# A change to a kernel

A Trainium2 kernel in raw Bass. Each change is traced through the code before it is run; then its result is given, and at the end why.

## The inputs

The reference program's inputs, by name, type and shape:

~~~text
L0_attn_x: float32 [8, 256, 128]
L0_attn_norm_w: float32 [128]
L0_attn_in_proj_w: float32 [772, 128]
L0_attn_conv_w: float32 [256, 4]
L0_attn_conv_b: float32 [256]
L0_attn_A_log: float32 [4]
L0_attn_D: float32 [4]
L0_attn_dt_bias: float32 [4]
L0_attn_out_proj_w: float32 [128, 256]
L0_ffn_norm_gamma: float32 [128]
L0_ffn_slot_norm_gamma: float32 [128]
L0_ffn_slot_embeds: float32 [8, 64, 128]
L0_ffn_w1: float32 [8, 128, 512]
L0_ffn_b1: float32 [8, 512]
L0_ffn_w2: float32 [8, 512, 128]
L0_ffn_b2: float32 [8, 128]
L0_c: float32 [8, 128]
L0_wmod: float32 [128, 768]
~~~

## The kernel

This version passes the check below. Parts that the changes do not touch are left out, as marked.

~~~python
import concourse.bass as bass
from concourse import mybir
from contextlib import ExitStack
def kernel_body(
    nc: bass.Bass,
    x: bass.AP,
    norm_w: bass.AP,
    in_proj_w: bass.AP,
    conv_w: bass.AP,
    conv_b: bass.AP,
    A_log: bass.AP,
    D: bass.AP,
# ... lines 13 to 24 left out
):
# ... lines 26 to 28 left out
    AX = mybir.AxisListType
    B, L, DM = x.shape
    H = A_log.shape[0]
    DI = out_proj_w.shape[1]
    HD = DI // H
    TAPS = conv_w.shape[1]
    E, S, _ = slot_embeds.shape
    HID = w1.shape[2]
    P = 128
    CT = DI // P
    NT = L // P
    SL = E * S
    MT = SL // P
    HC = HID // P
    BP = 2
    TP = BP * NT
    W = BP * L
# ... lines 46 to 54 left out
    with ctx:
# ... lines 56 to 58 left out
        def sem(name, count=1):
            per_pass[name] = count
            return name, [ctx.enter_context(nc.semaphore(f"{name}_{j}")) for j in range(2)]
        def wait(eng, s, j, it, k=None):
            name, sems = s
            n = per_pass[name]
            eng.wait_ge(sems[j], it * n + (n if k is None else k))
# ... lines 66 to 73 left out
        neg_half = sb("neg_half", [P, TP])
# ... lines 75 to 83 left out
        spare = as_loaded[:, (ROW_BLOCKS + 7 + MT + CT) * P:(ROW_BLOCKS + 7 + MT + 2 * CT + 2 * BP * CT) * P]
        spare = spare.rearrange("p (n k d) -> p n k d", k=CT, d=P)
        diag_d = spare[:, 0, :, :]
        wo_gated = [spare[:, 1 + BP * j:1 + BP * (j + 1), :, :] for j in range(2)]
        dt_nat = sb("dt_nat", [H, P])
# ... lines 89 to 95 left out
        blk = sb("blk", [P, 2, H])
        dtb_row = sb("dtb_row", [P, H])
        expA_row = sb("expA_row", [P, H])
        expA_t = sb("expA_t", [P, H])
        RB1, RB2 = 0, E * HC
# ... lines 101 to 103 left out
        VR = RSG + 1
        vec_nat = sb("vec_nat", [VR, P])
        vecT = sb("vecT", [P, VR])
# ... lines 107 to 113 left out
        slotsT = sb("slotsT", [P, E, B, S])
# ... lines 115 to 118 left out
        xin = two("xin", [P, TP, P])
        bst = two("bst", [P, TP, 6])
        mv = two("mv", [P, TP, 2])
        root = two("root", [P, TP])
        ms = two("ms", [P, TP])
        hh = two("hh", [P, TP, P])
        basis = two("basis", [P, TP, P])
        mods_bc = two("mods_bc", [P, BP, 5, P])
        xntok = two("xntok", [P, TP, P])
# ... lines 128 to 133 left out
        dv = two("dv", [P, 8, TP * H])
        Q = two("Q", [P, TP, P], bf16)
        ksm = two("ksm", [P, W], bf16)
        rsm = two("rsm", [P, H, W], bf16)
        gm = two("gm", [P, BP, 3, P])
        seg_e = two("seg_e", [P, 3, 512])
        seg_m = two("seg_m", [P, 3, 512])
        xn2tok = two("xn2tok", [P, TP, P + 1])
        rshift = two("rshift", [P, NT], bf16)
        cshift = two("cshift", [P, MT], bf16)
        rcs = two("rcs", [P, MT])
        lt_sb = [t[:, 0:NT, :] for t in seg_e]
        e_disp = [t[:, 0:NT, :] for t in seg_m]
        dtx = [t[:, :, :].rearrange("p k t -> p (k t)").rearrange("p (t c) -> p t c", t=TP) for t in xcT]
        xn2T = CTr
        slots = [t[:, :].rearrange("p (m d) -> p m d", m=MT) for t in BT]
        bank = [ctx.enter_context(nc.psum_tensor(f"bank{i}", [P, 512], fp32)) for i in range(8)]
        s_c, s_vec, s_wmod, s_wmod_b, s_w, s_dt, s_wo, s_se, s_small = [
            ctx.enter_context(nc.semaphore(n))
            for n in ("s_c", "s_vec", "s_wmod", "s_wmod_b", "s_w", "s_dt", "s_wo", "s_se", "s_small")]
        s_pool = ctx.enter_context(nc.semaphore("s_pool"))
        s_pe0 = ctx.enter_context(nc.semaphore("s_pe0"))
        s_dve0 = ctx.enter_context(nc.semaphore("s_dve0"))
        s_act0 = ctx.enter_context(nc.semaphore("s_act0"))
        s_ready = ctx.enter_context(nc.semaphore("s_ready"))
        s_mod = ctx.enter_context(nc.semaphore("s_mod"))
        s_eo_ones = ctx.enter_context(nc.semaphore("s_eo_ones"))
        x_in = sem("x_in", 16)
# ... lines 162 to 168 stand in the diff
        xnT_ps = sem("xnT_ps")
        xnT_done = sem("xnT_done")
        pool_own = sem("pool_own", 17)
        proj_ps = sem("proj_ps", 5)
        z_ps = sem("z_ps", 2)
        nabs_done = sem("nabs_done")
        edt_done = sem("edt_done")
        rec_done = sem("rec_done")
        xbc_done = sem("xbc_done", 4)
        conv_done = sem("conv_done", 2)
        silu_done = sem("silu_done", 4)
        w_done = sem("w_done")
        cum_ps = sem("cum_ps")
        parts_done = sem("parts_done")
        parts_ps = sem("parts_ps")
        ksm_done = sem("ksm_done")
        rsm_in = sem("rsm_in", 16)
        g_ps = sem("g_ps", 2)
        g_done = sem("g_done", 2)
        xht_ps = sem("xht_ps", 2)
        dtx_done = sem("dtx_done", 2)
        seg_ps = sem("seg_ps", 6)
        seg_done = sem("seg_done", 6)
        m_done = sem("m_done", 6)
        y_ps = sem("y_ps", 2)
        yg_done = sem("yg_done", 2)
# ... lines 195 to 201 stand in the diff
        xn2T_ps = sem("xn2T_ps", 2)
        xn2T_done = sem("xn2T_done", 2)
        lt_ps = sem("lt_ps", 4)
        lt_done = sem("lt_done", 4)
        rshift_done = sem("rshift_done", 2)
        ls_ps = sem("ls_ps", 4)
        cshift_done = sem("cshift_done", 2)
        shift_ps = sem("shift_ps", 8)
        disp_done = sem("disp_done", 4)
        comb_done = sem("comb_done", 4)
        slots_ps = sem("slots_ps", 4)
        slots_done = sem("slots_done", 2)
# ... lines 214 to 219 left out
        w2_sb = two("w2_sb", [P, HC, P])
        act_h = [zsT[0], zsT[1]], [xcT[0], xcT[1]]
        gate_bc = seg_e[0][:, 0:2, :].rearrange("p a (b d) -> p (a b) d", d=P)
        b2_bc = seg_e[0][:, 2, :].rearrange("p (m d) -> p m d", d=P)
        AHEAD, AHEAD_B = 2, B // 2
        w1_ahead = [t[:, :, :].rearrange("p t d -> p (t d)") for t in xntok]
        pre = [t[:, :, :].rearrange("p t d -> p (t d)") for t in xin], [t[:, :] for t in xnT]
        w1_ahead_in = sem("w1_ahead_in", 16)
        pre_ps = sem("pre_ps", HC // 2)
        pre_done = sem("pre_done", HC // 2)
        w1_in = sem("w1_in", 16)
        w2_in = sem("w2_in", 16)
        hid_ps = sem("hid_ps", HC)
        gelu_done = sem("gelu_done", HC)
# ... lines 234 to 243 left out
        PASSES = B // (2 * BP)
        EARLY = B - BP
        VV, NABS, EDT, U, U2, PP, DTH, WD = range(8)
        U4 = NABS
        POOL_VAR1, POOL_MS1, POOL_DT, POOL_BASIS, POOL_VAR, POOL_MS = 1, 2, 2, 13, 14, 16
        N_VEC, N_SMALL = 16 * 6, 16 * (3 + H)
# ... lines 250 to 272 left out
        def tile_cols(t, n=P):
            return slice(t * n, t * n + n)
        block = ctx.enter_context(nc.Block())
        @block.sync
        def _(sp):
            x_v = x.rearrange("b (n p) d -> p (b n) d", p=P)
            out_v = out.rearrange("b (n p) d -> p (b n) d", p=P)
            def load_x(j, it):
                sp.dma_start(xin[j][:, :, :], x_v[:, bass.ds(it * 2 * TP + j * TP, TP), :]).then_inc(x_in[1][j], 16)
# ... lines 282 to 288 left out
            sp.dma_start(dtb_row[:, :],
                         dt_bias.rearrange("(o h) -> o h", o=1).broadcast_to((P, H))).then_inc(s_small, 16)
            sp.dma_start(expA_row[:, :],
                         A_log.rearrange("(o h) -> o h", o=1).broadcast_to((P, H))).then_inc(s_small, 16)
            for h in range(H):
                sp.dma_start(d_col[(h % 2) * HD:(h % 2 + 1) * HD, h // 2:h // 2 + 1],
                             D[h:h + 1].rearrange("(o h) -> o h", o=1).broadcast_to((HD, 1))).then_inc(s_small, 16)
            sp.dma_start(se_nat[:, :, :],
                         slot_embeds.rearrange("(n a) s d -> (a s) n d", a=P // S)).then_inc(s_se, 16)
            sp.dma_start(wo_nat[:, :], out_proj_w).then_inc(s_wo, 16)
            def load_mods(j, it):
                m0 = 2 if it == 0 else 0
                for bi in range(BP):
                    sp.dma_start(mods_bc[j][:, bi, m0:5, :].rearrange("p m d -> p (m d)"),
                                 mod_dram[bass.ds(it * 2 * BP + (j * BP + bi), 1), m0 * P:5 * P].broadcast_to((P, (5 - m0) * P))
# ... lines 304 to 314 left out
            def next_mods(j, it):
                if it == 0:
                    return
                wait_before(sp, h2_done, j, it)
                load_mods(j, it)
            def send_parts(j, it):
# ... lines 321 to 324 left out
                sp.dma_start(rsm[j][0:3, :, :], ksm[j][PART_ROW:PART_ROW + 3 * H, :]).then_inc(rsm_in[1][j], 16)
# ... lines 326 to 329 left out
            def load_w2(j, it):
                sp.dma_start(w2_sb[j][:, :, :],
                             w2[bass.ds(it * 2 + j, 1), :, :].rearrange("o (c p) d -> p (o c) d", p=P)
                             ).then_inc(w2_in[1][j], 16)
            for j in range(2):
                wait(sp, xnT_ps, j, PASSES - 1)
                sp.dma_start(w1_ahead[j], w1[AHEAD + j:AHEAD + j + 1, :, :].rearrange("o d h -> d (o h)")
# ... lines 337 to 344 left out
            for e in range(2):
                sp.dma_start(b2_bc[e * S:(e + 1) * S, :, :],
                             b2.rearrange("(o m e) d -> o e m d", o=1, e=2)[:, e, :, :].broadcast_to((S, MT, P))
                             ).then_inc(s_rows_bc, 16)
            for it in range(E // 2 - 1):
                for j in range(2):
                    wait(sp, hid_ps, j, it)
# ... lines 352 to 364 left out
        def _(pool):
# ... lines 366 to 373 left out
            for j in range(2):
                nc.gpsimd.memset(Q[j][:, :, 0:3], -1.0).then_inc(s_pool, 1)
                nc.gpsimd.memset(Q[j][:, :, 3:P], 0.0).then_inc(s_pool, 1)
                nc.gpsimd.memset(xn2tok[j][:, :, P:P + 1], 1.0).then_inc(s_pool, 1)
            pool.wait_ge(s_pool, 11)
            nc.gpsimd.tensor_copy(ident_b[:, :], ident[:, :]).then_inc(s_pool, 1)
            nc.gpsimd.tensor_single_scalar(neg_ident[:, :], ident[:, :], -1.0, ALU.mult).then_inc(s_pool, 1)
            nc.gpsimd.affine_select(out=future[:, :], in_=future[:, :], compare_op=ALU.is_ge, fill=-1e30, base=0,
                                    pattern=[[1, P]], channel_multiplier=-1).then_inc(s_pool, 1)
            nc.gpsimd.tensor_tensor(blk[:, 0, :], ident[:, PART_ROW:PART_ROW + H],
                                    ident[:, PART_ROW + H:PART_ROW + 2 * H], ALU.add).then_inc(s_pool, 1)
            pool.wait_ge(s_pool, 15)
            nc.gpsimd.tensor_tensor(blk[:, 1, :], blk[:, 0, :],
                                    ident[:, PART_ROW + 2 * H:PART_ROW + 3 * H], ALU.add).then_inc(s_pool, 1)
# ... lines 388 to 392 left out
            def inverse_root(kind, done, at, ready, src, k, tiles):
                def visit(j, it):
                    wait(pool, done, j, it, k)
                    nc.gpsimd.tensor_scalar(root[j][:, tiles], src(j)[:, tiles],
                                            (LN_EPS, RMS_EPS, NORM_FLOOR ** 2 / DM)[kind], None,
                                            ALU.max if kind == 2 else ALU.add).then_inc(pool_own[1][j], 1)
                    wait(pool, pool_own, j, it, at)
                    nc.gpsimd.tensor_tensor(root[j][:, tiles], root[j][:, tiles], neg_half[:, tiles], ALU.pow
                                            ).then_inc(ready[1][j], 1)
# ... lines 402 to 404 left out
            def ms_root(bi):
                return inverse_root(2, ms2_done, POOL_MS + bi, ms_root_done, mean_squares, bi + 1, of_batch(bi))
            def add_basis(j, it):
                wait(pool, h_done, j, it)
                wait(pool, mods_in, j, it)
                for bi in range(BP):
                    t = slice(bi * NT, (bi + 1) * NT)
                    q = nc.gpsimd.tensor_tensor(basis[j][:, t, :], hh[j][:, t, :],
                                                mods_bc[j][:, bi, 2, :].unsqueeze(1).broadcast_to((P, NT, P)), ALU.mult)
                q.then_inc(pool_own[1][j], 1)
                wait(pool, pool_own, j, it, POOL_BASIS)
                nc.gpsimd.tensor_tensor(basis[j][:, :, :], basis[j][:, :, :], xin[j][:, :, :], ALU.add
# ... lines 417 to 419 left out
            def gate_weights(j, it):
# ... lines 421 to 423 left out
                for bi in range(BP):
                    q = nc.gpsimd.tensor_tensor(wo_gated[j][:, bi, :, :], woT[:, :, :],
                                                mods_bc[j][:, bi, 2, :].unsqueeze(1).broadcast_to((P, CT, P)), ALU.mult)
                q.then_inc(basis_done[1][j], 1)
            def softplus(j, it):
                d = dv[j]
# ... lines 430 to 432 left out
                nc.gpsimd.tensor_tensor(d[:, U, :], d[:, U, :], d[:, EDT, :], ALU.mult).then_inc(pool_own[1][j], 1)
                wait(pool, pool_own, j, it, POOL_DT + 2)
                nc.gpsimd.tensor_tensor(d[:, U2, :], d[:, U, :], d[:, U, :], ALU.mult).then_inc(pool_own[1][j], 1)
                wait(pool, pool_own, j, it, POOL_DT + 3)
                nc.gpsimd.tensor_tensor(d[:, U4, :], d[:, U2, :], d[:, U2, :], ALU.mult)
                for k, to in ((0, DTH), (2, EDT), (4, PP)):
                    q = nc.gpsimd.tensor_scalar(d[:, to, :], d[:, U2, :], 2.0 * ATANH[k + 1], 2.0 * ATANH[k],
                                                ALU.mult, ALU.add)
                q.then_inc(pool_own[1][j], 1)
                wait(pool, pool_own, j, it, POOL_DT + 4)
                nc.gpsimd.tensor_tensor(d[:, PP, :], d[:, PP, :], d[:, U4, :], ALU.mult).then_inc(pool_own[1][j], 1)
                wait(pool, pool_own, j, it, POOL_DT + 5)
                nc.gpsimd.tensor_tensor(d[:, PP, :], d[:, PP, :], d[:, EDT, :], ALU.add).then_inc(pool_own[1][j], 1)
                wait(pool, pool_own, j, it, POOL_DT + 6)
                nc.gpsimd.tensor_tensor(d[:, PP, :], d[:, PP, :], d[:, U4, :], ALU.mult).then_inc(pool_own[1][j], 1)
                wait(pool, pool_own, j, it, POOL_DT + 7)
                nc.gpsimd.tensor_tensor(d[:, PP, :], d[:, PP, :], d[:, DTH, :], ALU.add).then_inc(pool_own[1][j], 1)
                wait(pool, pool_own, j, it, POOL_DT + 8)
                nc.gpsimd.tensor_tensor(d[:, PP, :], d[:, PP, :], d[:, U, :], ALU.mult).then_inc(pool_own[1][j], 1)
                wait(pool, pool_own, j, it, POOL_DT + 9)
                nc.gpsimd.tensor_tensor(d[:, DTH, :], d[:, PP, :], d[:, VV, :], ALU.add).then_inc(pool_own[1][j], 1)
# ... lines 454 to 456 left out
                nc.gpsimd.tensor_tensor(d[:, WD, :].rearrange("p (t h) -> p t h", h=H),
                                        d[:, DTH, :].rearrange("p (t h) -> p t h", h=H),
                                        expA_t[:, :].unsqueeze(1).broadcast_to((P, TP, H)), ALU.mult
                                        ).then_inc(w_done[1][j], 1)
            var_root1 = inverse_root(0, var_done, POOL_VAR1, root_done, variances, 1, slice(0, TP))
            ms_root1 = inverse_root(1, ms_done, POOL_MS1, root_done, mean_squares, 1, slice(0, TP))
# ... lines 463 to 470 left out
        def _(pe):
# ... lines 472 to 480 left out
            def first_mods(j):
                o = bank[5 + j][:, :].rearrange("p (b m d) -> p b m d", b=BP, m=2)
                for bi in range(BP):
                    b = j * BP + bi
                    nc.tensor.matmul(o[:, bi, :, :].rearrange("p m d -> p (m d)"), cs[:, b:b + 1].broadcast_to((P, P)),
                                     wmod_sb[:, 0:2 * P], start=bi == 0, stop=False, skip_group_check=True)
                nc.tensor.matmul(o[:, :, 1, :], one.broadcast_to((P, P)), one.unsqueeze(1).broadcast_to((P, BP, P)),
# ... lines 488 to 490 left out
            for n in range(ROW_BLOCKS):
                q = nc.tensor.transpose(bank[1 + n // 4][:, tile_cols(n % 4)], w_nat[:, n, :], ident[:, :])
            pe.wait_ge(s_dt, 16)
            nc.tensor.transpose(bank[2][:, 2 * P:2 * P + H], dt_nat[:, :], ident[0:H, 0:H]).then_inc(s_pe0, 1)
# ... lines 495 to 503 left out
            def t_wo():
                pe.wait_ge(s_dve0, DVE_ROWS)
                pe.wait_ge(s_wo, 16)
                for k in range(CT):
                    q = nc.tensor.transpose(bank[7][:, tile_cols(k)], wo_nat[:, tile_cols(k)], ident[:, :])
                q.then_inc(s_pe0, 1)
            def t_slot_embeds():
                pe.wait_ge(s_act0, ACT_SE_UNIT)
                for m in range(MT):
                    q = nc.tensor.transpose(bank[4][:, tile_cols(m)], se_nat[:, m, :], ident[:, :])
                q.then_inc(s_pe0, 1)
            pe.wait_ge(s_pool, POOL_ALL)
            def t_xn(j, it):
# ... lines 517 to 520 left out
                for t in range(TP):
                    q = nc.tensor.transpose(bank[4 * j + 3][:, tile_cols(t)], xntok[j][:, t, 0:P], ident[:, :])
                q.then_inc(xnT_ps[1][j], 1)
            def t_xn2(bi):
                def visit(j, it):
                    wait(pe, xn2_done, j, it, bi + 1)
                    for n in range(NT):
                        q = nc.tensor.transpose(bank[4 * j + bi][:, L + n * P:L + (n + 1) * P],
                                                xn2tok[j][:, bi * NT + n, 0:P], ident[:, :])
                    q.then_inc(xn2T_ps[1][j], 1)
                return visit
            def project1(j, it):
# ... lines 533 to 536 left out
                for t in range(TP):
                    q = mm(b3[:, t * H:(t + 1) * H], xnT[j][:, tile_cols(t)], winT[:, DT0:ROWS])
# ... lines 539 to 552 left out
            def scores(j, it):
                wait(pe, xbc_done, j, it)
                for bi in range(BP):
# ... lines 556 to 560 left out
            def running_sums(j, it):
# ... lines 562 to 564 left out
                mm(o[:, 0:TP * H], causal[:, :], dv[j][:, WD, :], stop=False)
                w4 = dv[j][:, WD, :].rearrange("p (b n h) -> p b n h", b=BP, n=NT)
                o4 = o[:, 0:TP * H].rearrange("p (b n h) -> p b n h", b=BP, n=NT)
                mm(o4[:, :, 1, :], ones_sq[:, :], w4[:, :, 0, :], start=False).then_inc(cum_ps[1][j], 1)
            def part_rows(j, it):
                wait(pe, parts_done, j, it)
                o = bank[4 * j + 2][:, :].bitcast(bf16)
                for t in range(TP):
                    q = nc.tensor.transpose(o[:, tile_cols(t)], Q[j][:, t, :], ident_b[:, :])
                q.then_inc(parts_ps[1][j], 1)
            def t_xh(j, it):
                for bi in range(BP):
                    wait(pe, g_done, j, it, bi + 1)
                    wait(pe, silu_done, j, it, 4)
                    for n in range(NT):
                        for k in range(CT):
                            t = bi * NT + n
                            q = nc.tensor.transpose(bank[4 * j + bi][:, tile_cols(n * CT + k)],
                                                    xhT[j][:, k, tile_cols(t)], ident[:, :])
                    q.then_inc(xht_ps[1][j], 1)
            def segment(f):
                def visit(j, it):
# ... lines 587 to 600 left out
                    else:
                        mm(o[:, :], ksm[j][:, bi * L + P:bi * L + L],
                           rsm[j][:, :, bi * L + P:(bi + 1) * L], stop=False)
                        mm(o[:, :].rearrange("p (h t) -> p h t", h=H), ident_b[:, :],
                           future[:, :].unsqueeze(1).broadcast_to((P, H, P)), start=False).then_inc(seg_ps[1][j], 1)
                return visit
            def y_of(bi):
                def visit(j, it):
# ... lines 609 to 616 left out
                    for g in range(NT):
                        for h in range(H):
# ... lines 619 to 621 left out
                            else:
                                o, s = o[:, P:L], seg_m[j][:, 2, tile_cols(h)]
# ... lines 624 to 627 left out
            def project_out(bi):
                def visit(j, it):
                    wait(pe, yg_done, j, it, bi + 1)
                    wait(pe, basis_done, j, it)
                    for n in range(NT):
                        t = bi * NT + n
                        for k in range(CT):
                            q = mm(bank[4 * j + bi][:, tile_cols(n)], xhT[j][:, k, tile_cols(t)], wo_gated[j][:, bi, k, :],
# ... lines 636 to 642 left out
            def logits(bi):
                def visit(j, it):
# ... lines 645 to 647 left out
                    else:
                        wait(pe, seg_done, j, it)
                        if it == PASSES - 1:
                            wait(pe, pre_done, j, 0)
                    for n in range(NT):
                        mm(by_token(j, bi, n)[:, :], xn2T[j][:, tile_cols(bi * NT + n)],
                           snT[:, :]).then_inc(lt_ps[1][j], 1)
                return visit
            def t_logits(bi):
                def visit(j, it):
# ... lines 658 to 661 left out
                    wait(pe, lt_done, j, it, 2 * bi + 2)
                    for m in range(MT):
                        o = by_slot(j, bi, m // 2)
                        for n in range(NT):
                            at = (m % 2) * L + n * P
                            q = nc.tensor.matmul(o[:, at:at + P], lt_sb[j][:, n, tile_cols(m)], ident[:, :],
                                                 is_transpose=True, start=at == 0, stop=at == 512 - P,
# ... lines 669 to 672 left out
            def shifts(bi):
                def visit(j, it):
                    wait(pe, rshift_done, j, it, bi + 1)
                    wait(pe, cshift_done, j, it, bi + 1)
                    for n in range(NT):
                        for m in range(MT):
                            q = nc.tensor.matmul(by_token(j, bi, n)[:, tile_cols(m)],
# ... lines 680 to 682 left out
                    for m2 in range(2):
                        for n in range(NT):
                            q = nc.tensor.matmul(by_slot(j, bi, m2)[:, :].rearrange("p (m t) -> p m t", m=2)[:, :, tile_cols(n)],
                                                 rshift[j][:, n:n + 1].broadcast_to((P, P)),
# ... lines 687 to 690 left out
            def fill_slots(bi):
                def visit(j, it):
                    wait(pe, disp_done, j, it, 2 * bi + 2)
                    for m in range(MT):
                        o = by_token(j, bi, m // 2)[:, (m % 2) * (P + 1):(m % 2 + 1) * (P + 1)]
                        for n in range(NT):
                            q = mm(o, e_disp[j][:, n, tile_cols(m)], xn2tok[j][:, bi * NT + n, :],
# ... lines 698 to 701 left out
            def t_slots(bi):
                def visit(j, it):
                    wait(pe, slots_done, j, it, bi + 1)
                    wait(pe, comb_done, j, it, 2 * bi + 2)
                    for m in range(MT):
                        q = nc.tensor.transpose(bank[4 * j + 2][:, tile_cols(m)], slots[j][:, m, :], ident[:, :])
# ... lines 708 to 722 left out
            def ahead_hidden(j):
                def visit():
# ... lines 725 to 728 left out
                    for k in range(HC):
                        q = mm(bank[4 * j + 2 + k // 2][:, tile_cols(k % 2, AHEAD_B * S)], w1_ahead[j][:, tile_cols(k)],
                               slotsT[:, AHEAD + j, 0:AHEAD_B, :].rearrange("p b s -> p (b s)"))
# ... lines 732 to 734 left out
            def early_hidden():
# ... lines 736 to 738 left out
                for k in range(HC):
                    nc.tensor.matmul(bank[k][:, 0:EARLY * S], w1_sb[0][:, tile_cols(k)],
# ... lines 741 to 746 left out
            def hidden(it):
                for j in range(2):
                    wait(pe, w1_in, j, it)
                    e = it * 2 + j
                    b0 = EARLY if e == 0 else AHEAD_B if e in (AHEAD, AHEAD + 1) else 0
                    for k in range(HC):
                        if j == 0:
                            wait_before(pe, gelu_done, 1, it)
                        else:
                            wait(pe, gelu_done, 0, it, k + 1)
                        nc.tensor.matmul(bank[k][:, b0 * S:], w1_sb[j][:, tile_cols(k)],
                                         slotsT[:, it * 2 + j, b0:, :].rearrange("p b s -> p (b s)"),
                                         start=e > 0, stop=True, skip_group_check=True).then_inc(hid_ps[1][j], 1)
            def outputs(it):
                if it >= 2:
# ... lines 762 to 777 stand in the diff
            for it in range(E // 2):
                hidden(it)
                outputs(it)
            def combine(b):
                j, it = b % 2, b // 2
                for n in range(NT):
                    for m in range(MT):
                        q = mm(bank[2 * j + n][:, 0:P + 1], combT[:, b, m, tile_cols(n)], eo[:, b, m, :],
                               start=m == 0, stop=m == MT - 1)
                    q.then_inc(comb_out_ps[1][j], 1)
            pe.wait_ge(s_eo_ones, 1)
            for b in range(B):
                if b % 4 == 0:
# ... lines 791 to 794 left out
        def _(act):
            A = nc.scalar.activation
# ... lines 797 to 799 left out
            A(cs_t[:, :], cT[:, :], ACT.Tanh, scale=0.5).then_inc(s_act0, 1)
            act.dma_start(dt_nat[:, :], in_proj_w[DT0:ROWS, :]).then_inc(s_dt, 16)
            vecs = [
                (RB1, E * HC, b1.rearrange("e (c p) -> (e c) p", p=P)),
# ... lines 804 to 811 left out
            def rsm_rows(j):
                act.wait_ge(s_pool, POOL_ALL)
                return A(rsm[j][:, :, :], blk[:, 1, :].unsqueeze(2).broadcast_to((P, H, W)), ACT.Copy)
            rsm_rows(0)
            def slot_squares():
                act.wait_ge(s_se, 16)
                for m in range(MT):
                    A(se_sq[:, :], se_nat[:, m, :], ACT.Square, scale=float(DM) ** -0.5,
                      accum_out=se_ss[:, m:m + 1]).then_inc(s_act0, 1)
                    act.wait_ge(s_act0, ACT_SE - MT + m + 1)
            def scale_win():
                act.wait_ge(s_dve0, DVE_VEC)
                act.wait_ge(s_pe0, PE_W)
                w = vecT[:, RNW:RNW + 1]
                A(winT[:, 0:512], bank[1][:, :], ACT.Identity, scale=w).then_inc(s_act0, 1)
                A(winT[:, 512:ROWS], bank[2][:, 0:ROWS - 512], ACT.Identity, scale=w).then_inc(s_act0, 1)
            def unit_slots():
                act.wait_ge(s_pool, POOL_SE)
                for m in range(MT):
                    q = A(se_nat[:, m, :], se_nat[:, m, :], ACT.Identity, scale=se_r[:, m:m + 1])
                q.then_inc(s_act0, 1)
            def copy_wo():
                act.wait_ge(s_pe0, PE_WO)
                A(woT[:, :, :], bank[7][:, 0:CT * P].rearrange("p (k d) -> p k d", k=CT), ACT.Copy).then_inc(s_act0, 1)
            def copy_sn():
                act.wait_ge(s_dve0, DVE_G)
                act.wait_ge(s_pe0, PE_SE)
                A(snT[:, :], bank[4][:, :], ACT.Identity, scale=g_all[:, :]).then_inc(s_act0, 1)
            def small_rows():
                act.wait_ge(s_small, N_SMALL)
                A(expA_t[:, :], expA_row[:, :], ACT.Exp)
                for k in range(CT):
                    q = A(diag_d[:, k, :], ident[:, :], ACT.Identity, scale=d_col[:, k:k + 1])
# ... lines 845 to 862 stand in the diff
                A(xnT[j][:, :], bank[4 * j + 3][:, :], ACT.Copy).then_inc(xnT_done[1][j], 1)
            def copy_xn2T(bi):
                def visit(j, it):
                    wait(act, xn2T_ps, j, it, bi + 1)
                    A(xn2T[j][:, bi * L:(bi + 1) * L], bank[4 * j + bi][:, L:2 * L], ACT.Copy
                      ).then_inc(xn2T_done[1][j], 1)
                return visit
            def first_tap(j, it):
                for k in range(CT):
                    wait(act, proj_ps, j, it, k + 2)
                    A(xcT[j][:, k, :], bank[4 * j + k][:, :], ACT.Identity, bias=vecT[:, RCB + k:RCB + k + 1],
                      scale=convw[:, k, TAPS - 1:TAPS]).then_inc(xbc_done[1][j], 1)
                wait(act, proj_ps, j, it, 4)
                A(BT[j][:, :], bank[4 * j + 2][:, :], ACT.Copy).then_inc(xbc_done[1][j], 1)
            def exp_dt(j, it):
                wait(act, nabs_done, j, it)
                A(dv[j][:, EDT, :], dv[j][:, NABS, :], ACT.Exp).then_inc(edt_done[1][j], 1)
            def copy_c(j, it):
                wait(act, proj_ps, j, it, 5)
                A(CTr[j][:, :], bank[4 * j + 3][:, :], ACT.Copy).then_inc(xbc_done[1][j], 1)
            def silu_z(k):
                def visit(j, it):
                    wait(act, z_ps, j, it, k + 1)
                    A(zsT[j][:, k, :], bank[4 * j + 2 + k][:, :], ACT.Silu).then_inc(silu_done[1][j], 1)
                return visit
            def silu_x(k):
                def visit(j, it):
                    wait(act, conv_done, j, it, k + 1)
                    A(xhT[j][:, k, :], xcT[j][:, k, :], ACT.Silu).then_inc(silu_done[1][j], 1)
                return visit
            def copy_scores(j, it):
                for bi in range(BP):
                    wait(act, g_ps, j, it, bi + 1)
                    A(gm[j][:, bi, :, :].rearrange("p n t -> p (n t)"), bank[4 * j + bi][:, 0:3 * P], ACT.Copy
                      ).then_inc(g_done[1][j], 1)
            def copy_parts(j, it):
                wait(act, parts_ps, j, it)
                A(ksm[j][:, :], bank[4 * j + 2][:, :].bitcast(bf16)[:, 0:W], ACT.Copy).then_inc(ksm_done[1][j], 1)
            def decay(f):
                def visit(j, it):
# ... lines 903 to 905 left out
                    A(seg_e[j][:, f % 3, :], bank[4 * j + 2 + f % 2][:, :], ACT.Exp).then_inc(seg_done[1][j], 1)
                return visit
            def copy_logits(bi):
                def visit(j, it):
                    for n in range(NT):
                        wait(act, lt_ps, j, it, 2 * bi + n + 1)
                        A(lt_sb[j][:, n, :], bank[4 * j + (2, 0)[bi] + n][:, :], ACT.Copy).then_inc(lt_done[1][j], 1)
                return visit
            def exps(bi):
                def visit(j, it):
                    for n in range(NT):
                        wait(act, shift_ps, j, it, 4 * bi + n + 1)
                        A(e_disp[j][:, n, :], bank[4 * j + (2, 0)[bi] + n][:, :], ACT.Exp).then_inc(disp_done[1][j], 1)
                    for m2 in range(2):
                        wait(act, shift_ps, j, it, 4 * bi + NT + m2 + 1)
                        A(combT[:, mods(j, it, bi), 2 * m2:2 * m2 + 2, :].rearrange("p b m t -> p (b m t)"),
                          bank[4 * j + (0, 2)[bi] + m2][:, :], ACT.Exp).then_inc(comb_done[1][j], 1)
                return visit
            def copy_slotsT(bi):
                def visit(j, it):
                    wait(act, slotsT_ps, j, it, bi + 1)
                    A(slotsT[:, :, mods(j, it, bi), :].rearrange("p e b s -> p e (b s)"),
                      bank[4 * j + 2][:, :].rearrange("p (e s) -> p e s", e=E),
                      ACT.Identity, scale=vecT[:, RG:RG + 1]).then_inc(slotsT_done[1][j], 1)
                return visit
            def copy_ahead(j):
                def visit():
                    for n in range(HC // 2):
# ... lines 934 to 936 left out
                        A(pre[j][n], bank[4 * j + 2 + n][:, :], ACT.Copy).then_inc(pre_done[1][j], 1)
                return visit
            visits = [((0, 6, 53, 56), mean_squares1), ((3, 12, 61, 65), copy_xnT), ((7, 14, 63, 68), exp_dt),
                      ((8, 15, 64, 69), first_tap), ((9, 17, 66, 73), copy_c), ((16, 22, 70, 76), silu_z(0)),
                      ((18, 24, 71, 78), silu_z(1)), ((19, 25, 72, 79), silu_x(0)), ((20, 26, 74, 80), silu_x(1)),
                      ((21, 29, 75, 83), copy_scores), ((23, 31, 77, 85), copy_parts), ((27, 33, 81, 87), decay(0)),
                      ((28, 34, 82, 88), decay(1)), ((30, 35, 84, 89), decay(2)), ((32, 38, 86, 92), decay(3)),
                      ((36, 39, 90, 93), decay(4)), ((37, 40, 91, 94), decay(5)),
                      ((41, 42, 95, 98), mean_squares2(0)), ((43, 47, 96, 101), mean_squares2(1)),
                      ((44, 48, 97, 102), copy_xn2T(0)), ((45, 49, 99, 103), copy_logits(0)),
                      ((46, 50, 100, 104), copy_xn2T(1)), ((51, 52, 105, 106), exps(0)),
                      ((54, 57, 107, 109), copy_logits(1)), ((55, 58, 108, 110), copy_slotsT(0)),
                      ((59, 60, 111, 112), exps(1)), ((62, 67, 113, 114), copy_slotsT(1))]
# ... lines 950 to 970 stand in the diff
            n0 = [0]
            def step0(q):
                n0[0] += 1
                q.then_inc(s_dve0, 1)
                dve.wait_ge(s_dve0, n0[0])
            dve.wait_ge(s_pe0, PE_C)
            step0(V.tensor_copy(cT[:, :], bank[0][:, P:P + B]))
            assert n0[0] == DVE_C
            dve.wait_ge(s_act0, ACT_TANH)
            step0(V.scalar_tensor_tensor(cs[:, :], cs_t[:, :], 1.0, cT[:, :], ALU.add, ALU.mult))
            step0(V.tensor_scalar(cs[:, :], cs[:, :], 0.5, None, ALU.mult))
            assert n0[0] == DVE_CS
# ... lines 983 to 988 left out
            def x1_tile(j, it, t, n=1):
                return x1tok[:, bass.ds(it * 2 * TP + (j * TP + t), n), :]
            def layer_input(layer, j, it, t):
                if layer == 0:
                    return xin[j][:, t, :]
                return x1_tile(j, it, t).rearrange("p t d -> p (t d)")
            def statistics_of(j, it, layer, tiles, own, done_signal):
                for t in tiles:
                    q = V.bn_stats(bst[j][:, t, :], layer_input(layer, j, it, t))
                step(j, it, q, own)
                for t in tiles:
                    q = V.bn_aggr(mv[j][:, t, :], bst[j][:, t, :])
                q.then_inc(done_signal[1][j], 1)
            def statistics1(j, it):
                wait(dve, x_in, j, it)
                statistics_of(j, it, 0, range(TP), own_norm1, var_done)
# ... lines 1005 to 1011 left out
            def vectors():
                dve.wait_ge(s_pe0, PE_VEC)
                step0(V.tensor_copy(vecT[:, :], bank[0][:, 0:VR]))
                assert n0[0] == DVE_VEC
                step0(V.tensor_tensor(g_all[:, :], vecT[:, RG:RG + 1], vecT[:, RSG:RSG + 1], ALU.mult))
                assert n0[0] == DVE_G
            def gate_of(g, sg):
                step0(V.tensor_scalar(sg, g, 0.0, 2.0, ALU.is_ge, ALU.mult))
                V.tensor_scalar(sg, sg, 1.0, None, ALU.subtract)
                step0(V.scalar_tensor_tensor(g, g, -1.0, g, ALU.mult, ALU.max))
                step0(V.tensor_scalar(g, g, 0.25, None, ALU.max))
                step0(V.tensor_tensor(g, g, sg, ALU.mult))
            def rows_of_mods():
                dve.wait_ge(s_pe0, PE_ROWS)
                for g, o in ((0, bank[7]), (1, bank[4])):
                    q = V.tensor_copy(mod_rows[:, 3 * g:3 * g + 3, :], o[0:B, 0:3 * P].rearrange("b (m d) -> b m d", m=3))
                step0(q)
                assert n0[0] == DVE_ROWS
                gate_of(mod_rows[:, 2:6:3, :], sgn_r[:, :, :])
                assert n0[0] == DVE_GATED
            def small_vectors():
                dve.wait_ge(s_small, N_SMALL)
                dve.wait_ge(s_pool, POOL_ALL)
            def mod_of(j, it, bi, m):
                if it == 0 and m < 2:
                    return bank[5 + j][:, (2 * bi + m) * P:(2 * bi + m + 1) * P]
                return mods_bc[j][:, bi, m, :]
            def centre(j, it, layer, batches, own):
                for bi in batches:
                    for t in range(bi * NT, (bi + 1) * NT):
# ... lines 1042 to 1053 stand in the diff
                else:
                    dve.wait_ge(s_pe0, PE_MOD[j])
                wait(dve, var_done, j, it)
# ... lines 1057 to 1067 stand in the diff
                V.tensor_tensor(xntok[j][:, :, :], hh[j][:, :, :], root[j][:, :].unsqueeze(2).broadcast_to((P, TP, P)),
                                ALU.mult).then_inc(xn_done[1][j], 1)
            def unit2(bi):
                def visit(j, it):
                    wait(dve, ms_root_done, j, it, bi + 1)
                    V.tensor_tensor(xn2tok[j][:, of_batch(bi), 0:P], hh[j][:, of_batch(bi), :],
                                    root[j][:, of_batch(bi)].unsqueeze(2).broadcast_to((P, NT, P)), ALU.mult
                                    ).then_inc(xn2_done[1][j], 1)
                return visit
            def dt_in(j, it):
                wait(dve, proj_ps, j, it, 1)
                d = dv[j]
                step(j, it, V.tensor_tensor(d[:, VV, :].rearrange("p (t h) -> p t h", h=H),
                                            bank[4 * j + 3][:, 0:TP * H].rearrange("p (t h) -> p t h", h=H),
                                            dtb_row[:, :].unsqueeze(1).broadcast_to((P, TP, H)), ALU.add))
                V.scalar_tensor_tensor(d[:, NABS, :], d[:, VV, :], -1.0, d[:, VV, :], ALU.mult, ALU.min
                                       ).then_inc(nabs_done[1][j], 1)
            def softplus_steps(j, it):
                wait(dve, edt_done, j, it)
                d = dv[j]
                yield V.tensor_scalar(d[:, U, :], d[:, EDT, :], 2.0, None, ALU.add)
                V.reciprocal(d[:, U, :], d[:, U, :]).then_inc(rec_done[1][j], 1)
            def conv_steps(j, it):
                for k in range(CT):
                    wait(dve, xbc_done, j, it, k + 1)
                    acc = xcT[j][:, k, :].rearrange("p (b t) -> p b t", b=BP)
                    src = bank[4 * j + k][:, :].rearrange("p (b t) -> p b t", b=BP)
                    for back in range(1, TAPS):
                        q = V.scalar_tensor_tensor(acc[:, :, back:L], src[:, :, 0:L - back],
                                                   convw[:, k, TAPS - 1 - back:TAPS - back],
                                                   acc[:, :, back:L], ALU.mult, ALU.add)
# ... lines 1099 to 1108 left out
                            continue
                        if last[n]:
                            wait(dve, own_rest, j, it, last[n])
                        last[n] = 0
                        try:
                            q = next(chains[n])
                        except StopIteration:
                            chains[n] = None
                            continue
                        if q is not None:
                            done[j][name] = done[j][name] % per_pass[name] + 1
                            last[n] = done[j][name]
                            q.then_inc(sems[j], 1)
# ... lines 1122 to 1128 stand in the diff
                step(j, it, V.tensor_tensor(r, cum, part(0), ALU.subtract))
                step(j, it, V.tensor_copy(part(1), r))
                step(j, it, V.tensor_tensor(r, r, part(1), ALU.subtract))
                V.tensor_copy(part(2), r).then_inc(parts_done[1][j], 1)
            def dt_times_x(j, it):
                for bi in range(BP):
                    wait(dve, xht_ps, j, it, bi + 1)
                    V.tensor_tensor(
                        dtx[j][:, bi * NT:(bi + 1) * NT, :].rearrange("p t (h d) -> p (t h) d", h=H),
                        bank[4 * j + bi][:, :].rearrange("p (g d) -> p g d", d=HD),
                        dv[j][:, DTH, bi * NT * H:(bi + 1) * NT * H].unsqueeze(2).broadcast_to((P, NT * H, HD)),
                        ALU.mult).then_inc(dtx_done[1][j], 1)
            def weigh(f):
                def visit(j, it):
# ... lines 1143 to 1148 left out
                    else:
                        n, s = H, gm[j][:, bi, 2, :]
                    w = 512 // n
                    V.tensor_tensor(seg_m[j][:, g, :].rearrange("p (h t) -> p h t", h=n),
                                    seg_e[j][:, g, :].rearrange("p (h t) -> p h t", h=n),
                                    s.unsqueeze(1).broadcast_to((P, n, w)), ALU.mult).then_inc(m_done[1][j], 1)
                return visit
            def gate(bi):
                def visit(j, it):
                    wait(dve, y_ps, j, it, bi + 1)
                    v = (slice(None), slice(None), slice(bi * L, (bi + 1) * L))
                    V.tensor_tensor(xhT[j][v], bank[4 * j + bi][:, :].rearrange("p (k t) -> p k t", k=CT), zsT[j][v],
                                    ALU.mult).then_inc(yg_done[1][j], 1)
                return visit
            def x1(bi):
                def visit(j, it):
                    wait(dve, basis_done, j, it, 1)
                    wait(dve, o_ps, j, it, bi + 1)
                    step(j, it, V.tensor_tensor(x1_tile(j, it, bi * NT, NT),
                                                bank[4 * j + bi][:, 0:L].rearrange("p (t d) -> p t d", t=NT),
                                                basis[j][:, of_batch(bi), :], ALU.add))
# ... lines 1170 to 1178 stand in the diff
                    for m2 in range(2):
                        wait(dve, ls_ps, j, it, 2 * bi + m2 + 1)
                        with nc.allow_low_precision("the shift of a softmax"):
                            q = V.reduce_max(cshift[j][:, 2 * m2:2 * m2 + 2],
                                             bank[4 * j + (0, 2)[bi] + m2][:, :].rearrange("p (m t) -> p m t", m=2), AX.X)
                    q.then_inc(cshift_done[1][j], 1)
                return visit
            def norm_slots(bi):
                def visit(j, it):
                    ps = [bank[4 * j + (2, 0)[bi] + m2][:, 0:2 * (P + 1)].rearrange("p (m d) -> p m d", m=2) for m2 in range(2)]
                    for m2 in range(2):
                        wait(dve, slots_ps, j, it, 2 * bi + m2 + 1)
                        q = V.reciprocal(rcs[j][:, 2 * m2:2 * m2 + 2], ps[m2][:, :, P])
                    step(j, it, q)
                    for m2 in range(2):
                        q = V.tensor_tensor(slots[j][:, 2 * m2:2 * m2 + 2, :], ps[m2][:, :, 0:P],
                                            rcs[j][:, 2 * m2:2 * m2 + 2].unsqueeze(2).broadcast_to((P, 2, P)), ALU.mult)
# ... lines 1196 to 1211 left out
            for it in range(E // 2):
                for g in range(2):
                    dve.wait_ge(eo_ps, 2 * it + g + 1)
                    o = eo[:, 4 * g:4 * g + 4, it, 0:P]
                    V.tensor_tensor(o, bank[4 + 2 * (it % 2) + g][:, :].rearrange("p (b d) -> p b d", d=P),
                                    b2_bc[:, it, :].unsqueeze(1).broadcast_to((P, 4, P)), ALU.add).then_inc(eo_sum, 1)
                    dve.wait_ge(eo_sum, 2 * it + g + 1)
                    V.tensor_tensor(o, o, gate_bc[:, 4 * g:4 * g + 4, :], ALU.mult).then_inc(eo_done, 1)
            for it in range(B // 2):
                for j in range(2):
                    for n in range(NT):
# ... lines 1223 to 1225 left out
                        V.reciprocal(rden[j][:, n:n + 1], ps[:, P:P + 1]).then_inc(rden_done, 1)
                        dve.wait_ge(rden_done, t + 1)
                        V.scalar_tensor_tensor(x1tok[:, t, :], ps[:, 0:P], rden[j][:, n:n + 1],
                                               x1tok[:, t, :], ALU.mult, ALU.add).then_inc(y_out[1][j], 1)
# ... lines 1230 to 1248 left out
~~~

## The check

Each version is built for the chip and then run in the instruction-level simulator with its race detector on. The run must end, and the outputs must be finite and agree with the reference within bounds. A version can fail by a data race, a semaphore race, a deadlock, NaN or inf, wrong values, a read of memory that it has not written, or a refusal by the build. The simulator fills memory that was never written with NaN and refuses most reads of bytes that still belong to an earlier tile. The race detector takes semaphore waits and drains, with what follows from them, as order. Queue order serves between TensorE's matmuls and transposes, except in the row-tile case below; on another engine it does not order a compute instruction's write after an earlier compute instruction's read, whatever the distance. It also counts as data races, when nothing orders them, two engines on one PSUM bank and 32-partition quadrant, reads included; two matmuls from different row tiles of one tiling mode into one bank and quadrant; and two Pool instructions in which different Q7 cores both read or both write the same 16 partitions, the cores being counted from each operand's start partition. A wait on an engine's compute instruction covers its earlier compute instructions. Most reads of SBUF or PSUM bytes last written under another tensor's name are refused, padding included.

## Change 1, to the kernel above

~~~diff
--- before.py
+++ after.py
@@ -162,7 +162,7 @@
         mods_in = sem("mods_in", 16 * BP)
         var_done = sem("var_done")
         root_done = sem("root_done", 2)
-        h_done = sem("h_done")
+        h_done = sem("h_done", TP)
         ms_done = sem("ms_done")
         basis_done = sem("basis_done", 2)
         xn_done = sem("xn_done")
@@ -195,7 +195,7 @@
         o_ps = sem("o_ps", 2)
         var2_done = sem("var2_done", 2)
         var_root_done = sem("var_root_done", 2)
-        h2_done = sem("h2_done", 2)
+        h2_done = sem("h2_done", TP)
         ms2_done = sem("ms2_done", 2)
         ms_root_done = sem("ms_root_done", 2)
         xn2_done = sem("xn2_done", 2)
@@ -762,16 +762,24 @@
                     pe.wait_ge(eo_done, 2 * (it - 1))
                 for g in range(2):
                     o = bank[4 + 2 * (it % 2) + g]
+                    ahead = it == AHEAD // 2 and g == 0
                     for k in range(HC):
-                        if g == 0:
-                            for j in range(2):
+                        for j in range(2):
+                            if g == 0:
                                 wait(pe, w2_in, j, it)
+                            if ahead:
+                                wait(pe, pre_done, j, 0, HC // 2 + k + 1)
+                            elif g == 0 or it == AHEAD // 2:
                                 wait(pe, gelu_done, j, it, k + 1)
                         for b in range(4):
                             for j in range(2):
                                 at = (4 * g + b) * S
+                                if ahead:
+                                    h = pre[j][k // 2][:, k % 2 * AHEAD_B * S + at:k % 2 * AHEAD_B * S + at + S]
+                                else:
+                                    h = act_h[j][k // 2][:, k % 2, at:at + S]
                                 q = nc.tensor.matmul(o[j * S:(j + 1) * S, tile_cols(b)],
-                                                     act_h[j][k // 2][:, k % 2, at:at + S], w2_sb[j][:, k, :],
+                                                     h, w2_sb[j][:, k, :],
                                                      start=k == 0 and b == 0, stop=k == HC - 1,
                                                      skip_group_check=True)
                     q.then_inc(eo_ps, 1)
@@ -845,18 +853,17 @@
                 q.then_inc(s_act0, 1)
             def mods(j, it, bi):
                 return bass.ds(it * 2 * BP + j * BP + bi, 1)
-            def squares(j, unused, tiles):
+            def squares(j, it, unused, tiles, ready):
                 for t in tiles:
+                    wait(act, ready, j, it, t + 1)
                     q = A(unused[:, t, 0:P], hh[j][:, t, :], ACT.Square, scale=float(DM) ** -0.5,
                           accum_out=ms[j][:, t:t + 1])
                 return q
             def mean_squares1(j, it):
-                wait(act, h_done, j, it)
-                squares(j, xntok[j], range(TP)).then_inc(ms_done[1][j], 1)
+                squares(j, it, xntok[j], range(TP), h_done).then_inc(ms_done[1][j], 1)
             def mean_squares2(bi):
                 def visit(j, it):
-                    wait(act, h2_done, j, it, bi + 1)
-                    squares(j, xn2tok[j], range(bi * NT, (bi + 1) * NT)).then_inc(ms2_done[1][j], 1)
+                    squares(j, it, xn2tok[j], range(bi * NT, (bi + 1) * NT), h2_done).then_inc(ms2_done[1][j], 1)
                 return visit
             def copy_xnT(j, it):
                 wait(act, xnT_ps, j, it)
@@ -950,21 +957,28 @@
             pipeline(act, visits, once=[(1, scale_win), (2, slot_squares), (4, unit_slots), (5, small_rows),
                                         (10, copy_wo), (11, copy_sn), (13, lambda: rsm_rows(1).then_inc(s_act0, 1)),
                                         (97.5, copy_ahead(0)), (101.5, copy_ahead(1))])
+            def b1_of(e, k):
+                return vecT[:, RB1 + e * HC + k:RB1 + e * HC + k + 1]
+            def gelus_ahead():
+                for j in range(2):
+                    for k in range(HC):
+                        h = pre[j][k // 2][:, tile_cols(k % 2, AHEAD_B * S)]
+                        wait(act, pre_done, j, 0, k // 2 + 1)
+                        A(h, h, ACT.Gelu, bias=b1_of(AHEAD + j, k)).then_inc(pre_done[1][j], 1)
             def gelus(it):
                 for j in range(2):
                     e = it * 2 + j
-                    b1_of = [vecT[:, RB1 + e * HC + k:RB1 + e * HC + k + 1] for k in range(HC)]
+                    at = AHEAD_B * S if e in (AHEAD, AHEAD + 1) else 0
                     for k in range(HC):
-                        o, at = act_h[j][k // 2][:, k % 2, :], 0
+                        wait(act, hid_ps, j, it, k + 1)
                         if it:
                             act.wait_ge(eo_ps, 2 * it)
-                        if e in (AHEAD, AHEAD + 1):
-                            at = AHEAD_B * S
-                            A(o[:, 0:at], pre[j][k // 2][:, tile_cols(k % 2, at)], ACT.Gelu, bias=b1_of[k])
-                        wait(act, hid_ps, j, it, k + 1)
-                        A(o[:, at:], bank[k][:, at:], ACT.Gelu, bias=b1_of[k]).then_inc(gelu_done[1][j], 1)
+                        A(act_h[j][k // 2][:, k % 2, at:], bank[k][:, at:], ACT.Gelu, bias=b1_of(e, k)
+                          ).then_inc(gelu_done[1][j], 1)
             for it in range(E // 2):
                 gelus(it)
+                if it == 0:
+                    gelus_ahead()
         @block.vector
         def _(dve):
             V = nc.vector
@@ -1042,12 +1056,12 @@
                         q = V.scalar_tensor_tensor(hh[j][:, t, :], layer_input(layer, j, it, t), mv[j][:, t, 0:1],
                                                    mod_of(j, it, bi, 3 * layer + 1), ALU.subtract, ALU.mult)
                 step(j, it, q, own)
-            def modulation(j, it, layer, batches):
+            def modulation(j, it, layer, batches, ready):
                 for bi in batches:
                     for t in range(bi * NT, (bi + 1) * NT):
                         q = V.scalar_tensor_tensor(hh[j][:, t, :], hh[j][:, t, :], root[j][:, t:t + 1],
-                                                   mod_of(j, it, bi, 3 * layer), ALU.mult, ALU.add)
-                return q
+                                                   mod_of(j, it, bi, 3 * layer), ALU.mult, ALU.add
+                                                   ).then_inc(ready[1][j], 1)
             def centre1(j, it):
                 if it:
                     wait(dve, mods_in, j, it)
@@ -1057,11 +1071,11 @@
                 centre(j, it, 0, range(BP), own_norm1)
             def modulate1(j, it):
                 wait(dve, root_done, j, it, 1)
-                modulation(j, it, 0, range(BP)).then_inc(h_done[1][j], 1)
+                modulation(j, it, 0, range(BP), h_done)
             def modulate2(bi):
                 def visit(j, it):
                     wait(dve, var_root_done, j, it, bi + 1)
-                    modulation(j, it, 1, [bi]).then_inc(h2_done[1][j], 1)
+                    modulation(j, it, 1, [bi], h2_done)
                 return visit
             def unit1(j, it):
                 wait(dve, root_done, j, it, 2)
@@ -1122,7 +1136,7 @@
             def parts(j, it):
                 wait(dve, cum_ps, j, it)
                 cum = bank[4 * j + 2][:, 0:TP * H].rearrange("p (t h) -> p t h", h=H)
-                r = bank[4 * j + 2][:, TP * H:2 * TP * H].rearrange("p (t h) -> p t h", h=H)
+                r = dv[j][:, PP, :].rearrange("p (t h) -> p t h", h=H)
                 def part(i):
                     return Q[j][:, :, PART_ROW + i * H:PART_ROW + (i + 1) * H]
                 step(j, it, V.tensor_copy(part(0), cum))
@@ -1170,9 +1184,11 @@
                 return visit
             def token_max(bi):
                 def visit(j, it):
-                    wait(dve, lt_done, j, it, 2 * bi + 2)
-                    with nc.allow_low_precision("the shift of a softmax"):
-                        V.reduce_max(rshift[j][:, :], lt_sb[j][:, :, :], AX.X).then_inc(rshift_done[1][j], 1)
+                    for n in range(NT):
+                        wait(dve, lt_done, j, it, 2 * bi + n + 1)
+                        with nc.allow_low_precision("the shift of a softmax"):
+                            q = V.reduce_max(rshift[j][:, n:n + 1], lt_sb[j][:, n, :], AX.X)
+                    q.then_inc(rshift_done[1][j], 1)
                 return visit
             def slot_max(bi):
                 def visit(j, it):
~~~

### Trace

1. The diff, hunk by hunk.
 - `h_done` and `h2_done` now count TP per pass.
 - `outputs` reads `pre` for `it == AHEAD // 2`, `g == 0`, waiting on `pre_done` there; its `g == 1` waits on `gelu_done`.
 - `squares` waits per tile on the `ready` semaphore it is given.
 - `gelus` loses its ahead half; the new `gelus_ahead` works in place on `pre` and adds to `pre_done`.
 - `modulation` increments `ready` once per tile.
 - `parts` keeps `r` in `dv[j][:, PP, :]` instead of bank 4j+2.
 - `token_max` reduces one n at a time.

2. Sizes. `seg_e` is [P, 3, 512] and `lt_sb` takes NT rows of it. `bank[4][:, :]` holds MT transposes, so MT = 4 and SL = 512. `eo[:, 4 * g:4 * g + 4]` over two g gives B = 8. `bank[k][:, b0 * S:]` then has 8·S = 512, so S = 64 and E = 8. `w = 512 // n` with n = H over 128 columns gives H = 4. `part_rows` fills W = 512, so TP = 4, NT = 2, L = 256, PASSES = 2. HC = 4 hidden banks, AHEAD_B = 4, AHEAD_B·S = 256.

3. Do the tile counts agree? `modulate1` runs t = 0..3 and raises `h_done` to 4·it + 1..4. `squares` waits for 4·it + t + 1. In pass 1, tile 0 waits for 5 and tile 3 for 8. `modulate2(0)` gives 1, 2 and `modulate2(1)` gives 3, 4. `mean_squares2(1)` has t = 2, 3 and waits for 3, 4. All increments come from VectorE, whose queue is strict FIFO by the Trainium skill's tensor engine page. `add_basis` and `wait_before(sp, h2_done, j, it)` use the full count and scale through `per_pass`. No printed wait passes an old k to either semaphore; the left-out lines cannot be checked.

4. Does an earlier Square meet an old reader? ScalarE writes `xntok[j][:, t]` while VectorE modulates hh tile t+1, which is other bytes. Old readers of `xntok` or `xn2tok` were PE transposes and fills of the previous pass. The wait on tile 0 covers everything VectorE did or waited for before it, and nothing that could order those readers stands between tiles 0 and 3 of one `modulation` call. The root rewrite by Pool follows `ms_done`, raised after ScalarE waited for the last tile of the group, so VectorE's reads of `root[:, t]` for that group are over.

5. `parts` and PP. The new operand is fp32 SBUF, [P, 16] seen as [P, 4, 4], legal for VectorE. `tensor_tensor(r, cum, part(0))` has one PSUM input; `r - part(1)` has two SBUF inputs, both starting at partition 0. Who uses PP? Pool writes it in `softplus` and last reads it in `d[:, DTH, :] = PP + VV`, followed by the WD multiply with `w_done`. `running_sums` reads WD and signals `cum_ps`; its opening lines are left out, though WD must be ready for the unchanged matmul to be right. `wait(dve, cum_ps, j, it)` thus follows Pool's last PP read. The first access of `r` is a write, so nothing stale is read.

6. The next pass's Pool write of PP: can it overtake VectorE's last read of `r`? Pool multiplies U by EDT after VectorE's reciprocal, whose signal is `rec_done`; that reciprocal is issued after the earlier `parts` on the same engine. The wait line is in 430 to 432, left out, but U itself needs it. Each dependent VectorE step in `parts` is inside `step(...)`, and the last copy reads an `r` whose subtract was stepped. The value `r` held in the PSUM columns given up had no other printed reader.

7. `token_max`. n = 0 waits for `lt_done` 4·it + 2bi + 1 and reads `lt_sb[:, 0, :]`; n = 1 waits for one more. The output is [P, 1] bf16 under `allow_low_precision`. WAR on `rshift`: its reader is PE's `shifts`. Both logits matmuls of one bi belong to one PE visit, so `shifts(bi-1)` lies before both or after both; the weaker wait loses nothing. `rshift_done` is raised on n = 1 only, keeping count 2 and covering n = 0.

8. `pre_done`. `copy_ahead(j)` gives 1, 2. `gelus_ahead` waits for k//2 + 1, that is 1, 1, 2, 2, then raises 3..6. All six come from ScalarE in order, so only the copies meet waits at 1 and 2, and the `logits` wait at 2 keeps its meaning. `outputs(1)`, g = 0, waits for `HC // 2 + k + 1` = 3, 4, 5, 6, matching the increment for each k.

9. Slices. Each `pre[j][n]` is 512 wide. Writer: `tile_cols(k % 2, 256)`. Reader for k = 3, b = 3: 256 + 192 to 512, inside. For g = 1, at = 256..448 reads `act_h`, whose `[:, k % 2, 256:]` is written by `gelus(1)` with at = 256. Bias index is AHEAD + j = 2, 3, the same experts. `pre` views are of xin and xnT under their own names.

10. Is any gelu read unguarded? it = 0, 2, 3: g = 0 waits for `gelu_done` on both j for each k; g = 1 follows on the same queue. it = 1: g = 1 waits by `it == AHEAD // 2`. ScalarE writes to `act_h` wait for `eo_ps` 2·it; at it = 2 that is 4, past `outputs(1)`. Its lower half, untouched in it = 1, is covered too.

11. Banks 6 and 7 at it = 1 were used by `ahead_hidden(1)` and read by `copy_ahead(1)`. The wait `pre_done` ≥ 3 follows those copies and `gelus(0)`. VectorE's older reads of these banks precede `slots_done`, on which the slotsT chain feeding `hidden` rests.

12. Deadlock? ScalarE: gelus(0), ahead, gelus(1). PE: hidden(0), outputs(0), hidden(1), outputs(1). `gelus(1)` needs `eo_ps` 2 from outputs(0), which needs only gelus(0) of ScalarE. `hidden(1)` j = 1 needs gelus(1) j = 0, which of hidden(1) needs only j = 0. No cycle.

13. Does anything overwrite xin or xnT before the later PE read? Printed late loads go to `w1_sb`, `w2_sb`, `b2_bc`; x loads belong to the passes. The definition of `w1_sb` is left out, so this is the residual risk.

14. Forecast: no fault found. The riskiest new access is PE's read of `pre` in `outputs(1)`, closed by `wait(pe, pre_done, j, 0, HC // 2 + k + 1)`; next is `r` in PP, closed by `wait(dve, cum_ps, j, it)`. The version should pass.

Verdict before the run: it passes the check (chance of passing: 87 in 100).

### Result

The version passed the check.

## Why change 1 passed

A near version failed with a data race:

~~~text
PsumBankConflict: PSUM bank conflict (core 0): Activation READ(bank2) and the earlier DVE READ(bank2) both use PSUM bank 2, partitions 0-31, and nothing orders them: the earlier instruction is DVE instruction #135 and engine Activation is only synchronized with DVE instructions through #124.
Prior Instruction I-2515 : DVE TensorReduce wait:S[lt_ps_0]>=1 out=[dt.bfloat16@rshift0_set:[[2, 128], [1, 1]]] in=[dt.float32@bank2_set:[[512, 128], [1, 512]]] op=AluOpType.max axis=AxisListType.X 
[cut]
~~~

From that version to this one:

~~~diff
--- before.py
+++ after.py
@@ -765,13 +765,10 @@
                     ahead = it == AHEAD // 2 and g == 0
                     for k in range(HC):
-                        if g == 0:
-                            for j in range(2):
+                        for j in range(2):
+                            if g == 0:
                                 wait(pe, w2_in, j, it)
-                                if ahead:
-                                    wait(pe, pre_done, j, 0, HC // 2 + k + 1)
-                                else:
-                                    wait(pe, gelu_done, j, it, k + 1)
-                        elif ahead:
-                            for j in range(2):
+                            if ahead:
+                                wait(pe, pre_done, j, 0, HC // 2 + k + 1)
+                            elif g == 0 or it == AHEAD // 2:
                                 wait(pe, gelu_done, j, it, k + 1)
                         for b in range(4):
@@ -1189,7 +1186,7 @@
                 def visit(j, it):
                     for n in range(NT):
-                        wait(dve, lt_ps, j, it, 2 * bi + n + 1)
+                        wait(dve, lt_done, j, it, 2 * bi + n + 1)
                         with nc.allow_low_precision("the shift of a softmax"):
-                            q = V.reduce_max(rshift[j][:, n:n + 1], bank[4 * j + (2, 0)[bi] + n][:, :], AX.X)
+                            q = V.reduce_max(rshift[j][:, n:n + 1], lt_sb[j][:, n, :], AX.X)
                     q.then_inc(rshift_done[1][j], 1)
                 return visit
~~~

The easiest place to break is `token_max`, now split per n. ScalarE's `copy_logits` waits for `lt_ps` at `2 * bi + n + 1` and reads the logits bank. The near version gave VectorE the same wait and bank: `wait(dve, lt_ps, j, it, 2 * bi + n + 1)`, then `reduce_max` over `bank[4 * j + (2, 0)[bi] + n]`. For j = 0, bi = 0, n = 0 that is bank 2 with `wait:S[lt_ps_0]>=1`, as I-2515 shows. The message calls it DVE READ against Activation READ. It names no ScalarE instruction; likely `copy_logits(0)`. The rule, in the check and the PSUM page, is that two engines may not use one bank and quadrant unordered, reads included.

Here `wait(dve, lt_done, j, it, 2 * bi + n + 1)` follows the copy of that n, and the operand `lt_sb[j][:, n, :]` is SBUF.

A second place is `outputs(1)` at g = 1. The near version's `elif ahead` sat where g is 1, yet `ahead` needs g == 0, so no `gelu_done` wait was made. `hidden(1)` covered j = 0 only, leaving `act_h[1]` racing (not run; the message stops earlier). Now `elif g == 0 or it == AHEAD // 2` makes that wait.

On a chip. No chip run of this version is shown, and a pass in the simulator leaves that open.

The trace in hindsight. The forecast was right. Step 7 quotes the wait and SBUF operand that keep `token_max` sound, but never asks about two readers of one bank, which is what the near version broke. Step 10 closes the g = 1 read with the right line. Step 13 is false in "Printed late loads go to `w1_sb`, `w2_sb`, `b2_bc`": the sync block also prints a load into `w1_ahead`, views of `xntok`; that is neither xin nor xnT, so its conclusion stands. The step also counts `w1_sb` among the printed loads, but no load into `w1_sb` is printed; only matmuls that read it are. Steps 3, 5, 6 and 13 rest partly on left-out lines: `wait_before`, the head of `running_sums`, the `rec_done` wait and the definition of `w1_sb`. The pass settles those doubts for the checker.

To carry over. When a reduction is split to start earlier, check whether its new wait and operand put it in the PSUM bank that another engine reads after the same signal. When a wait is moved into branches, evaluate each condition for every g and it, since a branch that can never be true removes the wait.
